# Perceiver-style stack with cross attention, state-space, attention and expert layers

A Trainium2 kernel in raw Bass, and a series of changes to it. Each change is traced through the code, then its result is given.

The cross attention first projects 16 context chunks on the PE. Query and key parts and values go through DRAM and return as `qm_stack`, `qe_stack`, `k_stack` and `v_grp` for `NG` = 8 groups of four heads. While `group_pass` issues the scores and value products of group g, it also issues the max matmuls of group g + 1 into `ps` banks 0 to 3; DVE reduces them in `max_pass`, and `max_turn` transposes the negated maxima into one row, which is copied to row `RS` = 96 of `qe_stack`. The scalar engine turns the scores in banks 4 and 5 into `probs`, and the value sums build up in banks 6 and 7. Counting semaphores order the engines, some of them preset with credits such as the 2 on `p_ready`, `mx_used` and `pv_done`.

## The inputs

The reference program's inputs, by name, type and shape:

~~~text
x: float32 [2, 256, 256]
ctx_512: float32 [2, 4096, 128]
L0_xattn_Wq: float32 [256, 256]
L0_xattn_Wkv: float32 [512, 128]
L0_xattn_Wo: float32 [256, 256]
L0_attn_conv_w: float32 [256, 1, 4]
L0_attn_conv_b: float32 [256]
L0_attn_A: float32 [256, 16]
L0_attn_Bp_w: float32 [16, 256]
L0_attn_Bp_b: float32 [16]
L0_attn_Cp_w: float32 [16, 256]
L0_attn_Cp_b: float32 [16]
L0_attn_D: float32 [256]
L0_attn_gate_w: float32 [256, 256]
L0_attn_gate_b: float32 [256]
L0_attn_out_w: float32 [256, 256]
L0_attn_out_b: float32 [256]
L0_attn_ln_g: float32 [256]
L0_attn_ln_b: float32 [256]
L0_ffn_w_freq_real: float32 [256, 256]
L0_ffn_w_freq_imag: float32 [256, 256]
L0_ffn_bias: float32 [256]
L1_xattn_Wq: float32 [256, 256]
L1_xattn_bq: float32 [256]
L1_xattn_Wk: float32 [128, 256]
L1_xattn_bk: float32 [256]
L1_xattn_Wv: float32 [128, 256]
L1_xattn_bv: float32 [256]
L1_attn_wq: float32 [256, 256]
L1_attn_bq: float32 [256]
L1_attn_wk: float32 [256, 256]
L1_attn_bk: float32 [256]
L1_attn_wv: float32 [256, 256]
L1_attn_bv: float32 [256]
L1_attn_wo: float32 [256, 256]
L1_attn_bo: float32 [256]
L1_ffn_W1: float32 [8, 1024, 256]
L1_ffn_W2: float32 [8, 256, 1024]
L1_ffn_Wr: float32 [8, 256]
~~~

## The kernel

This version passes the check below. Parts that the changes do not touch are left out, as marked.

~~~python
from contextlib import ExitStack
import numpy as np
import concourse.bass as bass
from concourse import mybir
F32 = mybir.dt.float32
F32R = mybir.dt.float32r
U32 = mybir.dt.uint32
ALU = mybir.AluOpType
ACT = mybir.ActivationFunctionType
AX = mybir.AxisListType
P = 128
B, L, D = 2, 256, 256
T = B * L
NT = T // P
QT = L // P
KF = D // P
S, LAT = 4096, 128
H, DH = 16, 16
SCALE = DH ** -0.5
EPS = 1e-5
NST, TAPS = 16, 4
E, F = 8, 1024
FT = F // P
TOPU = 5
HU = H * TOPU
GH = 4
NG = B * H // GH
KT = S // P
CK = 1024
NC = S // CK
PK = 512
NPC = B * S // PK
RB = 3 * DH
RS = 2 * RB
VW = GH * (DH + 1)
UNITS = 32
MAX_SLOTS = 84
TURN_SLOT = 29, 1
PRING = 4
ARENA = 11936
TURNS = {0: 1, 1: 2, 3: 3, 4: 4, 5: 5, 6: 6}
KST, VST = 16 * 2, 16
LOADQ, LOADK = 16 * 6, 16 * 3
VECS = ("L0_attn_conv_b", "L0_attn_D", "L0_attn_gate_b", "L1_xattn_bq", "L1_xattn_bk", "L1_attn_bq", "L1_attn_bk")
PACK = (("L0_attn_gate_w", D), ("L0_attn_out_w", D), ("L0_attn_Bp_w", NST), ("L0_attn_Cp_w", NST), ("L0_attn_Bp_w", NST),
        ("L0_attn_Cp_w", NST), ("L1_xattn_Wq", D), ("L1_xattn_Wk", LAT), ("L1_attn_wq", D), ("L1_attn_wk", D),
        ("L1_attn_wv", D), ("L1_attn_wo", D), ("L1_ffn_Wr", E), ("L0_attn_conv_w", TAPS), ("L0_attn_A", NST))
AS_IS = ("L1_xattn_Wq", "L0_attn_conv_w", "L0_attn_A")
ROWS = ("L0_attn_out_b", "L0_attn_ln_g", "L0_attn_ln_b", "L0_ffn_bias", "L1_xattn_bv", "L1_attn_bv", "L1_attn_bo",
        "L1_attn_bq")
def perceiver(nc, a):
    ctx = ExitStack()
    with ctx:
        def sb(name, shape, dt=F32):
            return ctx.enter_context(nc.sbuf_tensor(name, shape, dt))
        def sem(name):
            return ctx.enter_context(nc.semaphore(name))
        ps = ctx.enter_context(nc.psum_tensor("ps", [P, 8, 512], F32))
        def f32(v):
            return v.bitcast(F32)
        k_stack = sb("k_stack", [P, 2, 2, S], F32R)
        qm_stack = sb("qm_stack", [P, 2, 2, 2 * L], F32R)
        qe_stack = sb("qe_stack", [P, 2, 2, 2 * L], F32R)
        k_hi = sb("k_hi", [P, 2, 2, PK], F32R)
        k_lo = sb("k_lo", [P, 2, 2, PK], F32R)
# ... lines 66 to 72 left out
        ones_r = sb("ones_r", [1, P], F32R)
        q_hi = k_stack[:, 1, 0, 0:2 * T].rearrange("p (c t) -> p c t", c=2)
        q_lo = k_stack[:, 1, 0, 2 * T:4 * T].rearrange("p (c t) -> p c t", c=2)
        ident = sb("ident", [P, P])
        X = sb("X", [P, NT, D])
# ... lines 78 to 84 left out
        w_kv = sb("w_kv", [P, 2 * D])
        w_o = sb("w_o", [P, NG // B, D])
        w_all = sb("w_all", [P, KF, sum(n for _, n in PACK)])
        col = [0]
        def packed(*names):
            n = sum(w for _, w in names)
            v = w_all[:, :, col[0]:col[0] + n]
            col[0] += n
            return v
        w_gate, w_out, bc_w, w_q1, w_k1 = (packed(*PACK[i:j]) for i, j in ((0, 1), (1, 2), (2, 6), (6, 7), (7, 8)))
        w5 = [packed(PACK[i]) for i in range(8, 12)]
# ... lines 96 to 107 left out
        def carve(*shape):
            n = int(np.prod(shape))
            v = arena[:, off[0]:off[0] + n]
            off[0] += n
            assert off[0] <= ARENA, off[0]
            names = "abcd"[:len(shape)]
            if len(shape) == 1:
                return v
            return v.rearrange("p (%s) -> p %s" % (" ".join(names), " ".join(names)),
                               **{c: s for c, s in zip(names[1:], shape[1:])})
        v_grp = carve(2, KT, VW)
        probs = carve(PRING, 512)
        o_raw = carve(NG + 1, L)
        cx = carve(2, PK)
        v_stage = carve(2, NG // B, PK // P, VW)
        mxp = carve(8, NC)
        k_full = o_raw[:, 0:NG, :].rearrange("p g l -> p (g l)").rearrange("p (r k f) -> p r k f", r=2, k=2)
        off[0] = 0
        dft = carve(5, KF, D)
        wf = carve(2, KF, D)
        uf = carve(2, KF, D)
        assert off[0] <= 2 * KT * VW + PRING * 512 + (NG + 1) * L
        off[0] = 2 * KT * VW + PRING * 512 + (NG + 1) * L
        o_sum = carve(2, L)
        o_n = carve(NG, L)
        head_ones_t = sb("head_ones", [P, P])
        head_ones = head_ones_t[:, :]
# ... lines 135 to 148 left out
        ctxT = carve(S)
        ctxN = carve(KT, LAT)
        q1T = xn_T2
        qpT = carve(T)
# ... lines 153 to 186 left out
        w1, w2 = (carve(KF, F), w1_1), (w2_0, w2_1)
        parts6 = k_stack[:, :, :, :].rearrange("p a b k -> p (a b k)")
        def part6(i, par, n):
            lo = (4 * par + i) * KF * F
            return parts6[:, lo:lo + KF * F].rearrange("p (a b) -> p a b", a=n)
        w1_hi, w1_lo = ([part6(i, par, KF) for par in range(2)] for i in (0, 1))
        w2_hi, w2_lo = ([part6(i, par, FT) for par in range(2)] for i in (2, 3))
        stage1 = [v[:, :, :, :].rearrange("p a b k -> p (a b) k") for v in (qm_stack, qe_stack, k_hi, k_lo)]
        h_hi = [stage1[ft // 4][:, ft % 4, :] for ft in range(FT)]
        h_lo = [stage1[2 + ft // 4][:, ft % 4, :] for ft in range(FT)]
# ... lines 197 to 214 left out
        def flat6(v):
            return v.rearrange("p a b -> p (a b)")
        umask3 = sb("umask3", [HU, H, TOPU])
        umask = sb("umask", [HU, 8])
# ... lines 219 to 221 left out
        qd = nc.dram_tensor("q_parts", [2, NG, GH * DH, L], F32, kind="Internal").ap()
        kd = nc.dram_tensor("k_parts", [2, NG, GH * DH, S], F32, kind="Internal").ap()
        vd = nc.dram_tensor("v_parts", [NG, P, KT, VW], F32, kind="Internal").ap()
        sems = {}
        def s(name):
            if name not in sems:
                sems[name] = ctx.enter_context(nc.semaphore(name))
            return sems[name]
        block = ctx.enter_context(nc.Block())
        def scaled_rows(v, n):
            return v.unsqueeze(1).to_broadcast([P, n, D])
        @block.sync
        def _(sp):
# ... lines 235 to 242 left out
            def store_parts(b, nb, n, par):
                sp.wait_ge(s("kl_done"), 2 * n + 2)
                for i, part in enumerate((k_hi, k_lo)):
                    sp.dma_start(kd[i, 4 * b:4 * b + 4, :, bass.ds(nb * PK, PK)].rearrange(
                        "(c g) r k -> (g r) c k", g=2), f32(part[:, par, :, :])).then_inc(s(f"k_out{par}"), 16)
                sp.wait_ge(s("v_done"), 2 * n + 2 + 2)
                sp.dma_start(vd[4 * b:4 * b + 4, :, bass.ds(nb * 4, 4), :].rearrange("g p k v -> p g k v"),
                             v_stage[:, par, :, :, :]).then_inc(s(f"v_out{par}"), 16)
            def load_q(buf, name, g, par):
                for ab in range(2):
                    for blk, hl in enumerate((0, 0, 1)):
                        r = blk * 2 * DH + ab * DH
                        src = qd[hl, bass.ds(g, 1)].rearrange("g (r a d) q -> d (g r) a q", a=2, d=DH)[:, :, ab, :]
                        sp.dma_start(f32(buf[r:r + DH, par, :, ab * L:(ab + 1) * L]), src).then_inc(s(f"{name}{par}"), 16)
            def load_k(g, par, c):
                for blk, hl in enumerate((0, 1, 0)):
                    src = kd[hl, bass.ds(g, 1), :, c * CK:(c + 1) * CK].rearrange("g (r d) k -> d (g r) k", d=2 * DH)
                    sp.dma_start(f32(k_stack[blk * 2 * DH:(blk + 1) * 2 * DH, par, :, c * CK:(c + 1) * CK]), src
                                 ).then_inc(s(f"ks_in{par}{c}"), 16)
            def load_v(g, par):
                sp.dma_start(v_grp[:, par, :, :], vd[bass.ds(g, 1)].rearrange("g p k v -> p (g k) v")
                             ).then_inc(s(f"vs_in{par}"), 16)
            def chunk_traffic(b, nb, par, last=False):
                n = b * NPC // B + nb
                if not last:
                    sp.wait_ge(s("kv_ready"), 4 * n + 4)
                    load_ctx(n + 2, par)
                store_parts(b, nb, n, par)
            for n in range(NPC):
                b, nb, par = n // (NPC // B), n % (NPC // B), n % 2
                store_parts(b, nb, n, par)
                if n == 2:
                    sp.wait_ge(s("q_hi_ready"), KF)
                    sp.wait_ge(s("q_lo_ready"), KF)
                    for i, part in enumerate((q_hi, q_lo)):
                        for bb in range(B):
                            sp.dma_start(qd[i, 4 * bb:4 * bb + 4].rearrange("(c g) r q -> (g r) c q", g=2),
                                         f32(part[:, :, bb * L:(bb + 1) * L])).then_inc(s("q_out"), 16)
                elif n == 3:
                    sp.wait_ge(s("q_out"), 16 * 2 * B)
                    sp.wait_ge(s("q_zero"), 1)
                    load_q(qm_stack, "qm_in", 0, 0)
                if n in (3, 5, 7, 9):
                    c = (n - 3) // 2
                    for p2 in range(2):
                        sp.wait_ge(s(f"k_out{p2}"), KST * (c + 2))
                    load_k(0, 0, c)
                elif n == 11:
                    for p2 in range(2):
                        sp.wait_ge(s(f"v_out{p2}"), VST * (NC + 1))
                    sp.wait_ge(s("dft_done"), 1)
                    sp.wait_ge(s("q_zero"), 2)
                    load_q(qe_stack, "qe_in", 0, 0)
                    load_v(0, 0)
                elif n == 12:
                    load_q(qm_stack, "qm_in", 1, 1)
                elif n in (13, 14):
                    load_k(1, 1, n - 13)
            for c in range(2, NC):
                load_k(1, 1, c)
            load_q(qe_stack, "qe_in", 1, 1)
            load_v(1, 1)
            for par in range(2):
                sp.wait_ge(s(f"k_out{par}"), KST * (NPC // 2 + 1))
                sp.wait_ge(s(f"v_out{par}"), VST * (NPC // 2 + 1))
            with sp.Fori(0, NG // 2 - 1) as i:
                for par in range(2):
                    g = i * 2 + par
                    sp.wait_ge(s("mx_ready"), (g + 1) * UNITS)
                    load_q(qm_stack, "qm_in", g + 2, par)
                    for c in range(NC):
                        sp.wait_ge(s("s_ready"), 2 * KT * g + 2 * (KT // NC) * (c + 1))
                        load_k(g + 2, par, c)
                    load_q(qe_stack, "qe_in", g + 2, par)
                    sp.wait_ge(s("pv_done"), KT * (g + 1) + 2)
                    load_v(g + 2, par)
            for b in range(B):
# ... lines 320 to 325 left out
            def load_w1(e, par):
                sp.dma_start(w1[par].unsqueeze(1), a["w1T"][bass.ds(e, 1)].rearrange("e (c p) f -> p e c f", p=P)
                             ).then_inc(s(f"w1_in{par}"), 16)
            def load_w2(e, par):
                sp.dma_start(w2[par].unsqueeze(1), a["w2T"][bass.ds(e, 1)].rearrange("e (c p) d -> p e c d", p=P)
                             ).then_inc(s(f"w2_in{par}"), 16)
# ... lines 332 to 350 left out
            def step(ins):
                steps[0] += 1
                ins.then_inc(s("pool_step"), 1)
                pool.wait_ge(s("pool_step"), steps[0])
            def rstd_of(k):
                pool.wait_ge(s("ln_var"), k + 1)
                pool.tensor_tensor(rstd[:, :], mv[:, :, 1], minus_half[:, :], ALU.pow).then_inc(s("ln_rstd"), 1)
            def onezero(view, conds, fill=0.0):
                step(pool.memset(view, 1.0))
                for op, base, pat, mul in conds:
                    step(pool.affine_select(out=view, in_=view, compare_op=op, fill=fill, base=base,
                                            pattern=pat, channel_multiplier=mul))
# ... lines 363 to 412 left out
            def w1_low(e, par):
                pool.wait_ge(s("w1_hi_ready"), e + 1)
                pool.tensor_tensor(flat6(w1_lo[par]), flat6(w1[par]), f32(flat6(w1_hi[par])), ALU.subtract
                                   ).then_inc(s("w1_split"), 1)
            def w2_low(e, par):
                pool.wait_ge(s("w2_hi_ready"), e + 1)
                pool.tensor_tensor(flat6(w2_lo[par]), flat6(w2[par]), f32(flat6(w2_hi[par])), ALU.subtract
                                   ).then_inc(s("w2_split"), 1)
# ... lines 421 to 444 left out
        def _(act):
            act.sem_inc(s("v_done"), 2)
            act.sem_inc(s("k_copied"), 2)
            act.sem_inc(s("p_ready"), 2)
            act.sem_inc(s("o_evac"), 1)
            act.sem_inc(s("hs_ready"), 4)
# ... lines 451 to 453 left out
            def xnT_0(k):
                act.wait_ge(s("ln_tr"), TURNS[k])
                act.activation(xnT[:, 0, :], ps[:, 6, :], ACT.Copy).then_inc(s("lnT_a"), 1)
            def project_out(n, par, turn, more=True):
                act.wait_ge(s(f"k_out{par}"), KST * (turn + 1))
                for k in range(2):
                    act.wait_ge(s("kv_ready"), 4 * n + k + 1)
                    act.activation(k_hi[:, par, k, :], ps[:, 4 + k, :], ACT.Copy)
                    act.activation(k_full[:, par, k, :], ps[:, 4 + k, :], ACT.Copy).then_inc(s("k_copied"), 1)
                act.wait_ge(s(f"v_out{par}"), VST * (turn + 1))
                for k in range(2):
                    act.wait_ge(s("kv_ready"), 4 * n + k + 3)
                    for kk in range(2):
                        dst = v_stage[:, par, :, 2 * k + kk, :].rearrange("p g (j v) -> p g j v", v=DH + 1)
                        src = ps[:, 6 + k, kk * D:(kk + 1) * D].rearrange("p (g j v) -> p g j v", g=4, j=GH)
                        ins = act.activation(dst[:, :, :, 0:DH], src, ACT.Copy)
                    ins.then_inc(s("v_done"), 1)
                    if k == 1 and more:
                        act.dma_start(cx[:, par, :], a["ctxT"][:, bass.ds((n + 2) * PK, PK)]
                                      ).then_inc(s(f"cx_in{par}"), 16)
            act.wait_ge(s("v_ones"), 1)
            for n in range(2):
                project_out(n, n, 0)
            act.wait_ge(s("ln_tr"), 1)
            act.activation(xnT[:, 0, :], ps[:, 2, :], ACT.Copy).then_inc(s("lnT_a"), 1)
            for c in range(KF):
                act.wait_ge(s("q_ready"), c + 1)
                act.activation(q_hi[:, c, :], ps[:, c, :], ACT.Copy).then_inc(s("q_hi_ready"), 1)
            project_out(2, 0, 1)
            act.wait_ge(s("uf_ready"), 1)
            act.activation(uf[:, :, :, :].rearrange("p a b c -> p (a b c)"),
                           ps[:, 0:2, :].rearrange("p a b -> p (a b)"), ACT.Copy).then_inc(s("uf_done"), 1)
            project_out(3, 1, 1)
            with act.Fori(1, NPC // 4 - 1) as i:
                for u4 in range(4):
                    project_out(4 * i + u4, u4 % 2, 2 * i + u4 // 2)
            for n in range(NPC - 4, NPC):
                project_out(n, n % 2, n // 2, more=n + 2 < NPC)
            act.dma_start(w_all[:, :, :], a["packed"].rearrange("(c p) n -> p c n", p=P)).then_inc(s("w_in"), 16)
            act.dma_start(w_v1[:, :], a["wv1"]).then_inc(s("w_in"), 16)
            act.dma_start(bc_b[:, :], a["bc_b"]).then_inc(s("w_in"), 16)
            act.dma_start(vecs[:, :, :], a["vecs"]).then_inc(s("w_in"), 16)
            act.dma_start(rows[:, :, :], a["rows"].unsqueeze(0).to_broadcast([P, len(ROWS), D])
                          ).then_inc(s("w_in"), 16)
            def exp_pass(g, par):
                for st in range(KT):
                    for bk in range(2):
                        act.wait_ge(s("s_ready"), 2 * KT * g + 2 * st + bk + 1)
                        act.wait_ge(s("pv_done"), KT * g + st + 1)
                        act.activation(probs[:, (2 * st + bk) % PRING, :], ps[:, 4 + bk, :], ACT.Exp,
                                       scale=SCALE).then_inc(s("p_ready"), 1)
                    if st == 2:
                        act.wait_ge(s("pv_done"), KT * g + 2)
                        act.activation(o_raw[:, bass.ds(g, 1), :], ps[:, 7 - par, 0:L].unsqueeze(1),
                                       ACT.Copy).then_inc(s("o_evac"), 1)
            act.wait_ge(s("kl_done"), 2 * NPC)
            act.wait_ge(s("pv_zero"), 1)
            with act.Fori(0, NG // 2 - 1) as i:
                for par in range(2):
                    exp_pass(2 * i + par, par)
            for par in range(2):
                exp_pass(NG - 2 + par, par)
            act.wait_ge(s("pv_done"), KT * NG + 2)
            act.activation(o_raw[:, NG, :], ps[:, 7, 0:L], ACT.Copy).then_inc(s("o_evac"), 1)
            act.wait_ge(s("w_in"), 16 * 5)
            act.activation(a_dec[:, :, :], a_log[:, :, :], ACT.Exp).then_inc(s("act_step"), 1)
            act.wait_ge(s("act_step"), 1)
            act.activation(a_dec[:, :, :], a_dec[:, :, :], ACT.Exp, scale=-1.0).then_inc(s("a_dec_ready"), 1)
            xnT_0(1)
            for c in range(KF):
                act.wait_ge(s("conv_ready"), c + 1)
                act.activation(u[:, c, :], conv[:, c, :], ACT.Silu).then_inc(s("u_ready"), 1)
            for c in range(KF):
                act.wait_ge(s("gate_mm"), c + 1)
                act.activation(gate[:, c, :], ps[:, c, :], ACT.Silu, bias=vecs[:, GB, c:c + 1]
                               ).then_inc(s("gate_ready"), 1)
            for n in range(NST):
                act.wait_ge(s("c_ready"), n + 1)
                if n >= 2:
                    act.wait_ge(s("hc_ready"), 2 * (n - 1))
                act.activation(c_bc[:, n % 2, :], ps[:, 2 + n % 2, :], ACT.Copy).then_inc(s("c_bc_ready"), 1)
            xnT_0(3)
            def w1_high(e, par, i):
                act.wait_ge(s(f"w1_in{par}"), 16 * (i + 1))
                act.activation(flat6(w1_hi[par]), flat6(w1[par]), ACT.Copy).then_inc(s("w1_hi_ready"), 1)
            def w2_high(e, par, i):
                act.wait_ge(s(f"w2_in{par}"), 16 * (i + 1))
                act.activation(flat6(w2_hi[par]), flat6(w2[par]), ACT.Copy).then_inc(s("w2_hi_ready"), 1)
            xnT_0(4)
            for c in range(KF):
# ... lines 544 to 575 left out
            def expert(e, between):
                for ft in range(FT):
                    act.wait_ge(s("hm_ready"), FT * e + ft + 1)
                    act.wait_ge(s("h_split"), FT * e + ft + 1)
                    act.activation(h_f[:, ft % 4, :], ps[:, ft % 4, :], ACT.Silu).then_inc(s("hs_ready"), 1)
                    if ft in between:
                        between[ft]()
            def w2_next(e, par, i):
                act.wait_ge(s("y_ready"), e)
                w2_high(e + 1, 1 - par, i)
# ... lines 586 to 593 left out
        def _(pe):
            def mm(out, lhsT, rhs, start=True, stop=True):
                return pe.matmul(out, lhsT, rhs, start=start, stop=stop, skip_group_check=True)
            pe.sem_inc(s("pv_done"), 2)
            def transpose_xn(k, bank=6):
                pe.wait_ge(s("ln_xn"), TURNS[k])
                for c in range(KF):
                    for j in range(NT):
                        ins = pe.transpose(ps[:, bank + c, j * P:(j + 1) * P], xn[:, j, c * P:(c + 1) * P], ident[:, :])
                ins.then_inc(s("ln_tr"), 1)
                pe.wait_ge(s("lnT_a"), TURNS[k])
                pe.wait_ge(s("lnT_d"), TURNS[k])
# ... lines 606 to 629 left out
            for m in range(4):
                project(0, 1, m)
            pe.wait_ge(s("dft_in"), 32)
            pe.wait_ge(s("q_hi_ready"), KF)
            pe.wait_ge(s("q_lo_ready"), KF)
            terms = (((0, 0), (1, 2)), ((0, 1), (1, 0)))
            for r in range(2):
                for m in range(KF):
                    n = 0
                    for wi, ti in terms[r]:
                        for c in range(KF):
                            ins = mm(ps[:, r, m * D:(m + 1) * D], wf[:, wi, c, m * P:(m + 1) * P], dft[:, ti, c, :],
                                     n == 0, n == 3)
                            n += 1
            ins.then_inc(s("uf_ready"), 1)
            for m in range(4):
                project(1, 1, m)
            pe.wait_ge(s("uf_done"), 1)
            for m in range(KF):
                n = 0
                for r in range(2):
                    for c in range(KF):
                        ins = mm(ps[:, 2, m * D:(m + 1) * D], dft[:, 3 + r, c, m * P:(m + 1) * P], uf[:, r, c, :],
                                 n == 0, n == 3)
                        n += 1
            ins.then_inc(s("m_mm"), 1)
            def max_half(g, par, k):
                un, hf = k // 2, k % 2
                c, j, qt = un // 8, (un % 8) // 2, un % 2
                if k == 0:
                    pe.wait_ge(s(f"qm_in{par}"), LOADQ * grp(g, par))
                if k % 16 == 0:
                    pe.wait_ge(s(f"ks_in{par}{c}"), LOADK * grp(g, par))
                if k == 0 and not (isinstance(g, int) and g == 0):
                    pe.wait_ge(s("nm_row"), g)
                if hf == 0:
                    pe.wait_ge(s("mx_used"), UNITS * g + un + 1)
                q0 = (j % 2) * L + qt * P
                k0 = c * CK + hf * 512
                ins = mm(ps[:, 2 * (un % 2) + hf, :], qm_stack[0:RS, par, j // 2, q0:q0 + P],
                         k_stack[0:RS, par, j // 2, k0:k0 + 512])
                if hf == 1:
                    ins.then_inc(s("mx_ready"), 1)
            def grp(g, par):
                if isinstance(g, int):
                    return g // 2 + 1
                return loads[0]
            loads = [None]
            def max_turn(g):
                pe.wait_ge(s("nm_ready"), g + 1)
                for c in range(8):
                    ins = mm(ps[0:1, c // 4, (c % 4) * P:(c % 4 + 1) * P], nm_t[:, c:c + 1], ident_r[:, :])
                ins.then_inc(s("nmt_ready"), 1)
            def scores(g, par, st, bk):
                if st == 0 and bk == 0:
                    pe.wait_ge(s(f"qe_in{par}"), LOADQ * grp(g, par))
                    pe.wait_ge(s("nm_row"), (g + 1))
                pe.wait_ge(s("p_ready"), 2 * KT * g + 2 * st + bk + 1)
                mm(ps[:, 4 + bk, :], k_stack[0:RS + 1, par, bk, st * P:(st + 1) * P], qe_stack[0:RS + 1, par, bk, :]
                   ).then_inc(s("s_ready"), 1)
            def values(g, par, st):
                if st == 0:
                    pe.wait_ge(s(f"vs_in{par}"), 16 * grp(g, par))
                    pe.wait_ge(s("o_evac"), g + 1)
                pe.wait_ge(s("p_ready"), 2 * KT * g + 2 * st + 4)
                for j in range(GH):
                    ins = mm(ps[32 * j:32 * j + DH + 1, 6 + par, 0:L],
                             v_grp[:, par, st, j * (DH + 1):(j + 1) * (DH + 1)],
                             probs[:, (2 * st + j // 2) % PRING, (j % 2) * L:(j % 2 + 1) * L], st == 0, st == KT - 1)
                ins.then_inc(s("pv_done"), 1)
            def halves_at(st, slot):
                return [k for k in range(2 * UNITS) if k * MAX_SLOTS // (2 * UNITS) == 3 * st + slot]
            def group_pass(g, par, following, load_now, load_next):
                def max_part(st, slot):
                    if following:
                        loads[0] = load_next
                        for k in halves_at(st, slot):
                            max_half(g + 1, 1 - par, k)
                        if (st, slot) == TURN_SLOT:
                            max_turn(g + 1)
                def scores_part(st, bk):
                    if st + 1 < KT:
                        loads[0] = load_now
                        scores(g, par, st + 1, bk)
                    elif following:
                        loads[0] = load_next
                        scores(g + 1, 1 - par, 0, bk)
                for st in range(KT):
                    scores_part(st, 0)
                    max_part(st, 0)
                    scores_part(st, 1)
                    max_part(st, 1)
                    loads[0] = load_now
                    values(g, par, st)
                    max_part(st, 2)
            un = 0
            for n in range(4, NPC):
                for m in range(4):
                    project(n % 2, n // 2, m)
                    if n >= 5 and m >= 1 and un < UNITS:
                        if un == 0:
                            pe.wait_ge(s("m_ready"), 1)
                        max_half(0, 0, 2 * un)
                        max_half(0, 0, 2 * un + 1)
                        un += 1
            max_turn(0)
            pe.wait_ge(s("k_copied"), 2 * NPC + 2)
            pe.wait_ge(s("v_done"), 2 * NPC + 2)
            pe.wait_ge(s("pv_zero"), 1)
            pe.wait_ge(s("ones_rows"), 2)
            for bk in range(2):
                scores(0, 0, 0, bk)
            with pe.Fori(0, NG // 2 - 1) as i:
                group_pass(2 * i, 0, True, i + 1, i + 1)
                group_pass(2 * i + 1, 1, True, i + 1, i + 2)
            group_pass(NG - 2, 0, True, NG // 2, NG // 2)
            group_pass(NG - 1, 1, False, NG // 2, NG // 2)
            pe.wait_ge(s("o_evac"), NG + 2)
            pe.wait_ge(s("masks_ready"), 1)
            for g in range(NG):
                if g >= 2:
                    pe.wait_ge(s("o_norm"), g - 1)
                mm(ps[:, g % 2, 0:L], head_ones, o_raw[:, g + 1, :]).then_inc(s("o_sums"), 1)
            pe.wait_ge(s("wo_in"), 16 * GH)
            for j in range(NT):
                b = j // QT
                pe.wait_ge(s("o_norm"), 4 * (b + 1))
                for g in range(4):
                    ins = mm(ps[:, 2 + j // 2, (j % 2) * D:(j % 2 + 1) * D], o_n[:, 4 * b + g, (j % 2) * P:(j % 2 + 1) * P],
                             w_o[:, g, :], g == 0, g == 3)
            ins.then_inc(s("y1_ready"), 1)
            transpose_xn(1)
            pe.wait_ge(s("w_in"), 16 * 5)
            for m in range(KF):
                for c in range(KF):
                    ins = mm(ps[:, m, :], w_gate[:, c, m * P:(m + 1) * P], xnT[:, c, :], c == 0, c == KF - 1)
                ins.then_inc(s("gate_mm"), 1)
            pe.wait_ge(s("u_ready"), KF)
# ... lines 768 to 772 left out
            def add_states(n):
                for c in range(KF):
                    k = KF * n + c
                    pe.wait_ge(s("hc_ready"), k + 1)
                    mm(ps[:, 4 + c, :], ident[:, :], hc[:, k % 4, :], n == 0, n == NST - 1).then_inc(s("hc_used"), 1)
# ... lines 778 to 815 left out
            for b in range(B):
                pe.wait_ge(s("c4_in"), 32 * (b + 1))
                for un in range(8):
                    k = b * 8 + un
                    qt, c = un // 4, un % 4
                    if k >= 2:
                        pe.wait_ge(s("mx4_used"), k - 1)
                    if b and un < 2:
                        pe.wait_ge(s("p4_ready"), 8 * b)
                    for hf in range(2):
                        ins = mm(ps[:, 4 + 2 * (k % 2) + hf, :], qpT[:, b * L + qt * P:b * L + (qt + 1) * P],
                                 ctxT[:, c * CK + hf * 512:c * CK + (hf + 1) * 512])
                    ins.then_inc(s("mx4_ready"), 1)
                pe.wait_ge(s("nm4_cols"), b + 1)
# ... lines 830 to 833 left out
                def scores4(un):
                    k = b * 8 + un
                    if un >= 2:
                        pe.wait_ge(s("p4_ready"), k - 1)
                    for t in range(4):
                        kt = 4 * un + t
                        o = ps[:, 4 + 2 * (k % 2) + t // 2, (t % 2) * L:(t % 2 + 1) * L]
                        mm(o, ctxT[:, kt * P:(kt + 1) * P], qpT[:, b * L:(b + 1) * L], True, False)
                        ins = mm(o, ones_r[:, :], nm4[:, :], False, True)
                    ins.then_inc(s("s4_ready"), 1)
                def values4(un):
                    k = b * 8 + un
                    pe.wait_ge(s("p4_ready"), k + 1)
                    for t in range(4):
                        kt = 4 * un + t
                        ins = mm(ps[:, 0, 0:L], ctxN[:, kt, :], p4[:, k % 2, t * L:(t + 1) * L], kt == 0, kt == KT - 1)
                    ins.then_inc(s("av4_done"), 1)
                scores4(0)
# ... lines 852 to 942 left out
            with pe.Fori(0, E // 2) as i:
                for par in range(2):
# ... lines 945 to 956 left out
                    for ft in range(FT):
                        pe.wait_ge(s("h_split"), FT * e + ft + 1 + 4)
                        for j in range(NT):
                            n = 0
                            for v, w in ((h_hi, w2_hi), (h_hi, w2_lo), (h_lo, w2_hi)):
                                ins = mm(ps[:, 4 + j, 0:D], v[ft][:, j * P:(j + 1) * P], w[par][:, ft, :],
                                         ft == 0 and n == 0, ft == FT - 1 and n == 2)
                                n += 1
                    ins.then_inc(s("y_ready"), 1)
        @block.vector
        def _(dve):
            steps = [0]
            def step(ins):
                steps[0] += 1
                ins.then_inc(s("dve_step"), 1)
                dve.wait_ge(s("dve_step"), steps[0])
            dve.sem_inc(s("mx_used"), 2)
            dve.sem_inc(s("y_used"), NT)
            dve.sem_inc(s("h_split"), 4)
            def tiles(bank):
                return ps[:, bank:bank + 2, :].rearrange("p a (b d) -> p (a b) d", d=D)
            def layernorm(k, src, transposed=True):
                for j in range(NT):
                    ins = dve.bn_stats(stats[:, j, :], src[:, j, :])
# ... lines 981 to 986 left out
                for j in range(NT):
                    ins = dve.tensor_scalar(xn[:, j, :], src[:, j, :], mv[:, j, 0:1], rstd[:, j:j + 1],
                                            ALU.subtract, ALU.mult)
                if not transposed:
                    step(ins)
                    return
                ins.then_inc(s("ln_xn"), 1)
            def xnT_1(k):
                dve.wait_ge(s("ln_tr"), TURNS[k])
                dve.tensor_copy(xnT[:, 1, :], ps[:, 7, :]).then_inc(s("lnT_d"), 1)
            dve.memset(v_stage, 1.0).then_inc(s("v_ones"), 1)
            dve.wait_ge(s("x_in"), 16)
            layernorm(0, X)
            dve.memset(f32(qm_stack[:, :, :, :]), 0.0).then_inc(s("q_zero"), 1)
            dve.wait_ge(s("ln_tr"), 1)
            dve.tensor_copy(xnT[:, 1, :], ps[:, 3, :]).then_inc(s("lnT_d"), 1)
            for c in range(KF):
                dve.wait_ge(s("q_hi_ready"), c + 1)
                dve.tensor_tensor(q_lo[:, c, :], ps[:, c, :], f32(q_hi[:, c, :]), ALU.subtract
                                  ).then_inc(s("q_lo_ready"), 1)
            dve.memset(f32(qe_stack[:, :, :, :]), 0.0).then_inc(s("q_zero"), 1)
            dve.memset(w_o[:, :, :], 0.0).then_inc(s("wo_zero"), 1)
            dve.memset(f32(k_stack[RS:RS + 1, 0, :, :]), 1.0).then_inc(s("ones_rows"), 1)
            dve.wait_ge(s("q_out"), 16 * 2 * B)
            dve.memset(f32(k_stack[RS:RS + 1, 1, :, :]), 1.0).then_inc(s("ones_rows"), 1)
            dve.wait_ge(s("m_mm"), 1)
            dve.tensor_copy(m_dft[:, :, :].rearrange("p a b -> p (a b)"), ps[:, 2, :]).then_inc(s("m_ready"), 1)
            dve.wait_ge(s("m_ready"), 1)
            dve.sem_inc(s("dft_done"), 1)
            def max_pass(g, par):
                for un in range(UNITS):
                    c, j, qt = un // 8, (un % 8) // 2, un % 2
                    dve.wait_ge(s("mx_ready"), UNITS * g + un + 1)
                    dve.tensor_reduce(mxp[:, 2 * j + qt, c:c + 1],
                                      ps[:, 2 * (un % 2):2 * (un % 2) + 2, :].rearrange("p a b -> p (a b)"),
                                      AX.X, ALU.max).then_inc(s("mx_used"), 1)
                dve.wait_ge(s("mx_used"), UNITS * (g + 1) + 2)
                dve.tensor_reduce(nm_t[:, :], mxp, AX.X, ALU.max, negate=True).then_inc(s("nm_ready"), 1)
                dve.wait_ge(s("nmt_ready"), g + 1)
                dve.tensor_copy(qe_stack[RS:RS + 1, par, :, :], ps[0:1, 0:2, :]).then_inc(s("nm_row"), 1)
            dve.wait_ge(s("q_zero"), 2)
            max_pass(0, 0)
            dve.wait_ge(s("v_done"), 2 * NPC + 2)
            dve.memset(ps[:, 6:8, 0:L], 0.0).then_inc(s("pv_zero"), 1)
            with dve.Fori(0, NG // 2 - 1) as i:
                for par in range(2):
                    max_pass(2 * i + par + 1, 1 - par)
            max_pass(NG - 1, 1)
            for g in range(NG):
                dve.wait_ge(s("o_sums"), g + 1)
                step(dve.reciprocal(o_sum[:, g % 2, :], ps[:, g % 2, 0:L]))
                dve.tensor_tensor(o_n[:, g, :], o_raw[:, g + 1, :], o_sum[:, g % 2, :], ALU.mult
                                  ).then_inc(s("o_norm"), 1)
            dve.wait_ge(s("y1_ready"), 1)
            step(dve.tensor_tensor(X[:, :, :], X[:, :, :], tiles(2), ALU.add))
            layernorm(1, X)
            for c in range(KF):
                step(dve.memset(xpad[:, c, :, 0:TAPS - 1], 0.0))
            dve.wait_ge(s("ln_tr"), 2)
            xnT_1(1)
            dve.wait_ge(s("lnT_d"), 2)
            dve.wait_ge(s("lnT_a"), 2)
            dve.wait_ge(s("w_in"), 16 * 5)
            for c in range(KF):
                step(dve.tensor_copy(xpad[:, c, :, TAPS - 1:], xnT[:, c, :].rearrange("p (b l) -> p b l", b=B)))
                cv = conv[:, c, :].rearrange("p (b l) -> p b l", b=B)
# ... lines 1053 to 1101 left out
            def add_rows(i):
                step(dve.tensor_tensor(X[:, :, :], X[:, :, :], scaled_rows(rows[:, i, :], NT), ALU.add))
# ... lines 1104 to 1252 left out
_LAYOUT = {
# ... lines 1254 to 1263 left out
def dft_tables():
    k = np.arange(D)
    w = 2 * np.pi * ((k[:, None] * k[None, :]) % D) / D
    c, sn = np.cos(w), np.sin(w)
    return np.stack([c, sn, -sn, c / D, sn / D]).astype(np.float32)
def kernel(**inputs):
    import concourse.bacc as _bacc
# ... lines 1271 to 1285 left out
    for name, v in arrays.items():
        a[name[3:]] = nc.dram_tensor(name, v.shape, mybir.dt.from_np(v.dtype), kind="ExternalInput").ap()
    a["out"] = nc.dram_tensor("out", (T, D), F32, kind="ExternalOutput").ap()
    perceiver(nc, a)
    r = _run(nc, [arrays], core_ids=[0])
    return r.results[0]["out"].reshape(B, L, D)
~~~

## The check

Each version is built for the chip and then run in the instruction-level simulator with its race detector on. The run must end, and the outputs must be finite and agree with the reference within bounds. A version can fail by a data race (a PSUM bank conflict among them), a semaphore race, a deadlock, NaN or inf, wrong values, a read of memory that it has not written, or a refusal by the build. The simulator fills memory that was never written with NaN and refuses most reads of bytes that still belong to an earlier tile.

## Change 1, to the kernel above

~~~diff
--- before.py
+++ after.py
@@ -1023,7 +1023,7 @@
                 dve.wait_ge(s("mx_used"), UNITS * (g + 1) + 2)
                 dve.tensor_reduce(nm_t[:, :], mxp, AX.X, ALU.max, negate=True).then_inc(s("nm_ready"), 1)
                 dve.wait_ge(s("nmt_ready"), g + 1)
-                dve.tensor_copy(qe_stack[RS:RS + 1, par, :, :], ps[0:1, 0:2, :]).then_inc(s("nm_row"), 1)
+                dve.tensor_copy(qe_stack[RS:RS + 1, par, 0, :], ps[0:1, 0, :]).then_inc(s("nm_row"), 1)
             dve.wait_ge(s("q_zero"), 2)
             max_pass(0, 0)
             dve.wait_ge(s("v_done"), 2 * NPC + 2)
~~~

The `nm_row` copy in `max_pass` now moves only bank 0 of the max row from `ps` into `qe_stack`, instead of banks 0 and 1. Two things are to be checked: whether row `RS` of `qe_stack[:, par, 1, :]` holds the value that `scores` needs at `bk == 1`, and whether `nm_row` still covers every read of `ps` banks 0 and 1 before `max_half` overwrites them.

At `bk == 1` the matmul contracts 97 rows, and row 96 of `k_stack` is ones. `dve.memset(f32(qe_stack[:, :, :, :]), 0.0)` writes row 96 of `qe_stack`, DVE waits for `q_zero` at 2 before `max_pass(0, 0)`, and `load_q` fills rows `r:r + DH` with `r` at most 80, so rows 0 to 95. The row therefore holds 0.0, and heads 2 and 3 of each group reach Exp unshifted. Their sums and normalisers use the same `probs`, through the ones column that `v_stage` keeps, so a shift cancels in the division. The shift guards range alone: at `SCALE` = 0.25, Exp leaves fp32 near a score of 354, an average product of 22 on each of 16 channels. The printed lines do not bound the scores; the pass rests on their staying below this, as ordinary attention scores do.

DVE's reductions of bank 1 precede `nm_ready`, hence `max_turn`. After it the copy reads bank 0 and raises `nm_row`, once per group as before. `max_half` at `k == 0` waits `pe.wait_ge(s("nm_row"), g)`, which needs the copies of groups 0 to g − 1. Banks 0 and 1 are overwritten only after those reads.

Verdict: it passes the check.

Result: the version passed the check.

## Change 2, on top of change 1

~~~diff
--- before.py
+++ after.py
@@ -34,8 +34,8 @@
 RS = 2 * RB
 VW = GH * (DH + 1)
 UNITS = 32
-MAX_SLOTS = 84
-TURN_SLOT = 29, 1
+MAX_SLOTS = 88
+TURN_SLOT = 30, 1
 PRING = 4
 ARENA = 11936
 TURNS = {0: 1, 1: 2, 3: 3, 4: 4, 5: 5, 6: 6}
@@ -495,24 +495,31 @@
             act.dma_start(vecs[:, :, :], a["vecs"]).then_inc(s("w_in"), 16)
             act.dma_start(rows[:, :, :], a["rows"].unsqueeze(0).to_broadcast([P, len(ROWS), D])
                           ).then_inc(s("w_in"), 16)
-            def exp_pass(g, par):
+            def max_row(g, par):
+                act.wait_ge(s("nmt_ready"), g + 1)
+                act.activation(qe_stack[RS:RS + 1, par, 1, :], ps[0:1, 1, :], ACT.Copy).then_inc(s("nm_row_b"), 1)
+            def exp_pass(g, par, following=True):
                 for st in range(KT):
                     for bk in range(2):
                         act.wait_ge(s("s_ready"), 2 * KT * g + 2 * st + bk + 1)
                         act.wait_ge(s("pv_done"), KT * g + st + 1)
                         act.activation(probs[:, (2 * st + bk) % PRING, :], ps[:, 4 + bk, :], ACT.Exp,
                                        scale=SCALE).then_inc(s("p_ready"), 1)
+                    if st == TURN_SLOT[0] and following:
+                        max_row(g + 1, 1 - par)
                     if st == 2:
                         act.wait_ge(s("pv_done"), KT * g + 2)
                         act.activation(o_raw[:, bass.ds(g, 1), :], ps[:, 7 - par, 0:L].unsqueeze(1),
                                        ACT.Copy).then_inc(s("o_evac"), 1)
+            act.wait_ge(s("q_zero"), 2)
+            max_row(0, 0)
             act.wait_ge(s("kl_done"), 2 * NPC)
             act.wait_ge(s("pv_zero"), 1)
             with act.Fori(0, NG // 2 - 1) as i:
                 for par in range(2):
                     exp_pass(2 * i + par, par)
             for par in range(2):
-                exp_pass(NG - 2 + par, par)
+                exp_pass(NG - 2 + par, par, par == 0)
             act.wait_ge(s("pv_done"), KT * NG + 2)
             act.activation(o_raw[:, NG, :], ps[:, 7, 0:L], ACT.Copy).then_inc(s("o_evac"), 1)
             act.wait_ge(s("w_in"), 16 * 5)
@@ -662,6 +669,7 @@
                     pe.wait_ge(s(f"ks_in{par}{c}"), LOADK * grp(g, par))
                 if k == 0 and not (isinstance(g, int) and g == 0):
                     pe.wait_ge(s("nm_row"), g)
+                    pe.wait_ge(s("nm_row_b"), g)
                 if hf == 0:
                     pe.wait_ge(s("mx_used"), UNITS * g + un + 1)
                 q0 = (j % 2) * L + qt * P
~~~

The scalar engine gains `max_row`, which copies bank 1 of the max row and signals `nm_row_b`, `max_half` waits on that semaphore, and `MAX_SLOTS` and `TURN_SLOT` move later. Two things are to be checked: whether the `nmt_ready` wait inside `exp_pass` can always be met, and whether each `max_row` write to `qe_stack` is ordered before the `scores` matmul that reads it at `bk == 1`.

The last half falls at slot 63 · 88 // 64 = 86 and `max_turn(g + 1)` at 3 · 30 + 1 = 91. Ahead of it the PE issues `scores(g, par, 31, 1)`, whose `p_ready` wait, less the 2 preset credits, asks for 62 Exps of the group: those through `st` 30. ACT issues all 62 before `max_row`. `nm_ready` needs only reductions of units already issued, so the `nmt_ready` wait can be met.

For the first group, ACT runs `max_row(0, 0)` behind every `project_out`, and `nm_row_b` reports its write to `qe_stack[RS:RS + 1, par, 1, :]`. After `max_turn(0)` the PE waits for `k_copied`, `v_done`, `pv_zero` and `ones_rows`; what ACT adds there comes from its presets and from `project_out`, all ahead of `max_row`. `nm_row` reports DVE's copy for bank 0. At `bk == 1` the last wait is `p_ready` at 2, already met by `act.sem_inc(s("p_ready"), 2)`.

`nm_row_b` is waited for in `max_half` alone. The matmul of `scores(0, 0, 0, 1)` reads row 96 with nothing ordering it after ACT's write, so key tile 0 can miss the shift that later tiles get.

Verdict: it fails with a data race.

Result: the version failed with a data race.

~~~text
RaceCondition: Single-core race (core 0)
READ(qe_stack) without proper synchronization with prior op WRITE(qe_stack) which is Activation instruction #154, but this READ is only synchronized with Activation instructions through #148.
Prior Instruction I-1057 : ACT Activation wait:S[nmt_ready]>=1 out=[dt.float32r@qe_stack_set+197120:[[2048, 1], [1, 512]]] in=[dt.float32@ps_set+512:[[4096, 1], [1, 512]], 0, 1, 0] func=ActivationFunctionType.Copy  update:S[nm_row_b]++1
Current Instruction I-2989 :  PE Matmult wait:S[p_ready]>=2 out=[dt.float32@ps_set+2560:[[4096, 128], [1, 512]]] in=[dt.float32r@qe_stack_set+512:[[2048, 97], [1, 512]], dt.float32r@k_stack_set+4096:[[16384, 97], [1, 128]]] start_tensor_calc=True stop_tensor_calc=True tile_size=(128, 128) tile_position=(0, 0)  update:S[s_ready]++1
~~~

## Change 3, to the kernel above

~~~diff
--- before.py
+++ after.py
@@ -34,8 +34,6 @@
 RS = 2 * RB
 VW = GH * (DH + 1)
 UNITS = 32
-MAX_SLOTS = 84
-TURN_SLOT = 29, 1
 PRING = 4
 ARENA = 11936
 TURNS = {0: 1, 1: 2, 3: 3, 4: 4, 5: 5, 6: 6}
@@ -653,23 +651,21 @@
                                  n == 0, n == 3)
                         n += 1
             ins.then_inc(s("m_mm"), 1)
-            def max_half(g, par, k):
-                un, hf = k // 2, k % 2
+            def max_unit(g, par, un):
                 c, j, qt = un // 8, (un % 8) // 2, un % 2
-                if k == 0:
+                if un == 0:
                     pe.wait_ge(s(f"qm_in{par}"), LOADQ * grp(g, par))
-                if k % 16 == 0:
+                if un % 8 == 0:
                     pe.wait_ge(s(f"ks_in{par}{c}"), LOADK * grp(g, par))
-                if k == 0 and not (isinstance(g, int) and g == 0):
+                if un == 0 and not (isinstance(g, int) and g == 0):
                     pe.wait_ge(s("nm_row"), g)
-                if hf == 0:
-                    pe.wait_ge(s("mx_used"), UNITS * g + un + 1)
+                pe.wait_ge(s("mx_used"), UNITS * g + un + 1)
                 q0 = (j % 2) * L + qt * P
-                k0 = c * CK + hf * 512
-                ins = mm(ps[:, 2 * (un % 2) + hf, :], qm_stack[0:RS, par, j // 2, q0:q0 + P],
-                         k_stack[0:RS, par, j // 2, k0:k0 + 512])
-                if hf == 1:
-                    ins.then_inc(s("mx_ready"), 1)
+                for hf in range(2):
+                    k0 = c * CK + hf * 512
+                    ins = mm(ps[:, 2 * (un % 2) + hf, :], qm_stack[0:RS, par, j // 2, q0:q0 + P],
+                             k_stack[0:RS, par, j // 2, k0:k0 + 512])
+                ins.then_inc(s("mx_ready"), 1)
             def grp(g, par):
                 if isinstance(g, int):
                     return g // 2 + 1
@@ -680,13 +676,17 @@
                 for c in range(8):
                     ins = mm(ps[0:1, c // 4, (c % 4) * P:(c % 4 + 1) * P], nm_t[:, c:c + 1], ident_r[:, :])
                 ins.then_inc(s("nmt_ready"), 1)
-            def scores(g, par, st, bk):
-                if st == 0 and bk == 0:
+            def scores(g, par, st):
+                if st == 0:
                     pe.wait_ge(s(f"qe_in{par}"), LOADQ * grp(g, par))
-                    pe.wait_ge(s("nm_row"), (g + 1))
-                pe.wait_ge(s("p_ready"), 2 * KT * g + 2 * st + bk + 1)
-                mm(ps[:, 4 + bk, :], k_stack[0:RS + 1, par, bk, st * P:(st + 1) * P], qe_stack[0:RS + 1, par, bk, :]
-                   ).then_inc(s("s_ready"), 1)
+                    pe.wait_ge(s("nm_row"), g + 1)
+                for bk in range(2):
+                    pe.wait_ge(s("p_ready"), 2 * KT * g + 2 * st + bk + 1)
+                    for ab in range(2):
+                        ins = mm(ps[:, 4 + bk, ab * L:(ab + 1) * L],
+                                 k_stack[0:RS + 1, par, bk, st * P:(st + 1) * P],
+                                 qe_stack[0:RS + 1, par, bk, ab * L:(ab + 1) * L])
+                    ins.then_inc(s("s_ready"), 1)
             def values(g, par, st):
                 if st == 0:
                     pe.wait_ge(s(f"vs_in{par}"), 16 * grp(g, par))
@@ -697,31 +697,26 @@
                              v_grp[:, par, st, j * (DH + 1):(j + 1) * (DH + 1)],
                              probs[:, (2 * st + j // 2) % PRING, (j % 2) * L:(j % 2 + 1) * L], st == 0, st == KT - 1)
                 ins.then_inc(s("pv_done"), 1)
-            def halves_at(st, slot):
-                return [k for k in range(2 * UNITS) if k * MAX_SLOTS // (2 * UNITS) == 3 * st + slot]
+            def units_at(st):
+                lo = min(UNITS, (st * UNITS + 27) // 28)
+                hi = min(UNITS, ((st + 1) * UNITS + 27) // 28)
+                return range(lo, hi)
             def group_pass(g, par, following, load_now, load_next):
-                def max_part(st, slot):
+                for st in range(KT):
+                    if st + 1 < KT:
+                        loads[0] = load_now
+                        scores(g, par, st + 1)
+                    elif following:
+                        loads[0] = load_next
+                        scores(g + 1, 1 - par, 0)
                     if following:
                         loads[0] = load_next
-                        for k in halves_at(st, slot):
-                            max_half(g + 1, 1 - par, k)
-                        if (st, slot) == TURN_SLOT:
-                            max_turn(g + 1)
-                def scores_part(st, bk):
-                    if st + 1 < KT:
-                        loads[0] = load_now
-                        scores(g, par, st + 1, bk)
-                    elif following:
-                        loads[0] = load_next
-                        scores(g + 1, 1 - par, 0, bk)
-                for st in range(KT):
-                    scores_part(st, 0)
-                    max_part(st, 0)
-                    scores_part(st, 1)
-                    max_part(st, 1)
+                        for un in units_at(st):
+                            max_unit(g + 1, 1 - par, un)
+                            if un == UNITS - 1:
+                                max_turn(g + 1)
                     loads[0] = load_now
                     values(g, par, st)
-                    max_part(st, 2)
             un = 0
             for n in range(4, NPC):
                 for m in range(4):
@@ -729,16 +724,14 @@
                     if n >= 5 and m >= 1 and un < UNITS:
                         if un == 0:
                             pe.wait_ge(s("m_ready"), 1)
-                        max_half(0, 0, 2 * un)
-                        max_half(0, 0, 2 * un + 1)
+                        max_unit(0, 0, un)
                         un += 1
             max_turn(0)
             pe.wait_ge(s("k_copied"), 2 * NPC + 2)
             pe.wait_ge(s("v_done"), 2 * NPC + 2)
             pe.wait_ge(s("pv_zero"), 1)
             pe.wait_ge(s("ones_rows"), 2)
-            for bk in range(2):
-                scores(0, 0, 0, bk)
+            scores(0, 0, 0)
             with pe.Fori(0, NG // 2 - 1) as i:
                 group_pass(2 * i, 0, True, i + 1, i + 1)
                 group_pass(2 * i + 1, 1, True, i + 1, i + 2)
~~~

Max matmuls are issued as whole units by `max_unit` and `units_at`, `max_turn` follows the last unit, and `scores` handles both banks per call with two matmuls each. Two things are to be checked: whether `units_at` yields every unit once and in order before `max_turn`, and whether both halves of `ps[:, 4 + bk, :]` are intact when `s_ready` is raised.

In `units_at`, `hi` at `st` is the same expression as `lo` at `st + 1`, so the ranges join without gap or overlap. `lo` at 0 is 27 // 28 = 0, `hi` at 27 is 923 // 28 = 32, and from `st` 28 both are 32. Units 0 to 31 therefore come once and in order, and `max_turn` follows unit 31 at `st` 27, before `scores(g + 1, 1 - par, 0)` at `st` 31 waits for its `nm_row`. `mx_used` has 2 preset credits, so unit `un` waits for the reduction of unit `un` − 2, the previous user of its bank pair.

Each score bank gets columns 0 to 255 and then 256 to 511, each with `start=True`. The Trainium skill's PSUM page says such a start clears the bank's written bits, not its data, and neither half accumulates, so the first half stays. The TensorE page has matmuls complete in program order, so `s_ready` on the second covers both. The `p_ready` wait of each `bk` asks for the Exp that last read that bank, from `st` − 1, whose scores are already issued.

Verdict: it passes the check.

Result: the version passed the check.

## Change 4, to the kernel above

~~~diff
--- before.py
+++ after.py
@@ -34,8 +34,8 @@
 RS = 2 * RB
 VW = GH * (DH + 1)
 UNITS = 32
-MAX_SLOTS = 84
-TURN_SLOT = 29, 1
+MAX_SLOTS = 86
+TURN_SLOT = 29, 2
 PRING = 4
 ARENA = 11936
 TURNS = {0: 1, 1: 2, 3: 3, 4: 4, 5: 5, 6: 6}
@@ -495,24 +495,31 @@
             act.dma_start(vecs[:, :, :], a["vecs"]).then_inc(s("w_in"), 16)
             act.dma_start(rows[:, :, :], a["rows"].unsqueeze(0).to_broadcast([P, len(ROWS), D])
                           ).then_inc(s("w_in"), 16)
-            def exp_pass(g, par):
+            def max_row(g, par):
+                act.wait_ge(s("nmt_ready"), g + 1)
+                act.activation(qe_stack[RS:RS + 1, par, 1, :], ps[0:1, 1, :], ACT.Copy).then_inc(s("nm_row_b"), 1)
+            def exp_pass(g, par, following=True):
                 for st in range(KT):
                     for bk in range(2):
                         act.wait_ge(s("s_ready"), 2 * KT * g + 2 * st + bk + 1)
                         act.wait_ge(s("pv_done"), KT * g + st + 1)
                         act.activation(probs[:, (2 * st + bk) % PRING, :], ps[:, 4 + bk, :], ACT.Exp,
                                        scale=SCALE).then_inc(s("p_ready"), 1)
+                    if st == TURN_SLOT[0] and following:
+                        max_row(g + 1, 1 - par)
                     if st == 2:
                         act.wait_ge(s("pv_done"), KT * g + 2)
                         act.activation(o_raw[:, bass.ds(g, 1), :], ps[:, 7 - par, 0:L].unsqueeze(1),
                                        ACT.Copy).then_inc(s("o_evac"), 1)
+            act.wait_ge(s("q_zero"), 2)
+            max_row(0, 0)
             act.wait_ge(s("kl_done"), 2 * NPC)
             act.wait_ge(s("pv_zero"), 1)
             with act.Fori(0, NG // 2 - 1) as i:
                 for par in range(2):
                     exp_pass(2 * i + par, par)
             for par in range(2):
-                exp_pass(NG - 2 + par, par)
+                exp_pass(NG - 2 + par, par, par == 0)
             act.wait_ge(s("pv_done"), KT * NG + 2)
             act.activation(o_raw[:, NG, :], ps[:, 7, 0:L], ACT.Copy).then_inc(s("o_evac"), 1)
             act.wait_ge(s("w_in"), 16 * 5)
@@ -662,6 +669,7 @@
                     pe.wait_ge(s(f"ks_in{par}{c}"), LOADK * grp(g, par))
                 if k == 0 and not (isinstance(g, int) and g == 0):
                     pe.wait_ge(s("nm_row"), g)
+                    pe.wait_ge(s("nm_row_b"), g)
                 if hf == 0:
                     pe.wait_ge(s("mx_used"), UNITS * g + un + 1)
                 q0 = (j % 2) * L + qt * P
@@ -684,6 +692,8 @@
                 if st == 0 and bk == 0:
                     pe.wait_ge(s(f"qe_in{par}"), LOADQ * grp(g, par))
                     pe.wait_ge(s("nm_row"), (g + 1))
+                if st == 0 and bk == 1:
+                    pe.wait_ge(s("nm_row_b"), g + 1)
                 pe.wait_ge(s("p_ready"), 2 * KT * g + 2 * st + bk + 1)
                 mm(ps[:, 4 + bk, :], k_stack[0:RS + 1, par, bk, st * P:(st + 1) * P], qe_stack[0:RS + 1, par, bk, :]
                    ).then_inc(s("s_ready"), 1)
~~~

The scalar engine gains `max_row`, copying bank 1 of the max row and signalling `nm_row_b`; `max_half` and `scores` wait on it, and `MAX_SLOTS` and `TURN_SLOT` change. Two things are to be checked: whether `max_row` and the copy in `max_pass` are kept apart on `ps` bank 1 and `qe_stack`, and whether the `nmt_ready` wait in `exp_pass` can be met with the new `TURN_SLOT`.

`max_turn` writes `ps[0:1, 0:2, :]` and raises `nmt_ready`. In `max_pass`, DVE waits for `nmt_ready` at g + 1 and copies `ps[0:1, 0:2, :]`, so it reads banks 0 and 1. `max_row` on ACT waits for the same count and reads `ps[0:1, 1, :]`. DVE announces its copy by `nm_row`, ACT by `nm_row_b`, and both are waited for only on the PE. For group 0, ACT's other wait, `q_zero` at 2, lies before the whole `max_pass`. One increment releases both engines onto bank 1, partition 0, with nothing between them. The Trainium skill's PSUM page makes two engines on one bank and quadrant an error, two reads included, with wrong data on the chip. Both also write `qe_stack[RS:RS + 1, par, 1, :]` unordered; each copy reads `ps` before it writes, so the bank is met first.

The `nmt_ready` wait itself can be met: `max_turn` at slot 3 · 29 + 2 = 89 follows the last half at 63 · 86 // 64 = 84, and `values(g, par, 29)` before it needs 60 Exps, which ACT issues ahead of `max_row`.

Verdict: it fails with a data race.

Result: the version failed with a data race.

~~~text
PsumBankConflict: PSUM bank conflict (core 0): Activation READ(ps) and the earlier DVE READ(ps) both use PSUM bank 1, partitions 0-31, and nothing orders them: the earlier instruction is DVE instruction #57 and engine Activation is only synchronized with DVE instructions through #56. Two engines may not access one 2048-byte PSUM bank within the same 32-partition quadrant at the same time, reads included and whether or not their bytes overlap (here partitions 0-0 on DVE and 0-0 on Activation): the bank is one single-ported RAM per partition and the hardware does not arbitrate. On trn2 the NEFF runs to completion and NRT reports TRAINIUM_NC_ERROR_TYPE_PSUM_COLLISION (NRT_EXEC_COMPLETED_WITH_ERR, code 1004), a colliding read can return corrupted data and a colliding Activation or DVE write is mostly dropped; measured for every pairing of a PE write, an Activation read or write and a DVE read or write in one block, clean across quadrants and across banks. Order the two with a semaphore wait, or put them on different banks. (neuron-cc's scheduler fences such pairs, in a pass concourse does not run; Tile serializes the accesses to each PSUM bank.)
[cut]
~~~

## Change 5, on top of change 1

~~~diff
--- before.py
+++ after.py
@@ -495,24 +495,31 @@
             act.dma_start(vecs[:, :, :], a["vecs"]).then_inc(s("w_in"), 16)
             act.dma_start(rows[:, :, :], a["rows"].unsqueeze(0).to_broadcast([P, len(ROWS), D])
                           ).then_inc(s("w_in"), 16)
-            def exp_pass(g, par):
+            def max_row(g, par):
+                act.wait_ge(s("nmt_ready"), g + 1)
+                act.activation(qe_stack[RS:RS + 1, par, 1, :], ps[0:1, 1, :], ACT.Copy).then_inc(s("nm_row_b"), 1)
+            def exp_pass(g, par, following=True):
                 for st in range(KT):
                     for bk in range(2):
                         act.wait_ge(s("s_ready"), 2 * KT * g + 2 * st + bk + 1)
                         act.wait_ge(s("pv_done"), KT * g + st + 1)
                         act.activation(probs[:, (2 * st + bk) % PRING, :], ps[:, 4 + bk, :], ACT.Exp,
                                        scale=SCALE).then_inc(s("p_ready"), 1)
+                    if st == TURN_SLOT[0] and following:
+                        max_row(g + 1, 1 - par)
                     if st == 2:
                         act.wait_ge(s("pv_done"), KT * g + 2)
                         act.activation(o_raw[:, bass.ds(g, 1), :], ps[:, 7 - par, 0:L].unsqueeze(1),
                                        ACT.Copy).then_inc(s("o_evac"), 1)
+            act.wait_ge(s("q_zero"), 2)
+            max_row(0, 0)
             act.wait_ge(s("kl_done"), 2 * NPC)
             act.wait_ge(s("pv_zero"), 1)
             with act.Fori(0, NG // 2 - 1) as i:
                 for par in range(2):
                     exp_pass(2 * i + par, par)
             for par in range(2):
-                exp_pass(NG - 2 + par, par)
+                exp_pass(NG - 2 + par, par, par == 0)
             act.wait_ge(s("pv_done"), KT * NG + 2)
             act.activation(o_raw[:, NG, :], ps[:, 7, 0:L], ACT.Copy).then_inc(s("o_evac"), 1)
             act.wait_ge(s("w_in"), 16 * 5)
@@ -662,6 +669,7 @@
                     pe.wait_ge(s(f"ks_in{par}{c}"), LOADK * grp(g, par))
                 if k == 0 and not (isinstance(g, int) and g == 0):
                     pe.wait_ge(s("nm_row"), g)
+                    pe.wait_ge(s("nm_row_b"), g)
                 if hf == 0:
                     pe.wait_ge(s("mx_used"), UNITS * g + un + 1)
                 q0 = (j % 2) * L + qt * P
@@ -684,6 +692,8 @@
                 if st == 0 and bk == 0:
                     pe.wait_ge(s(f"qe_in{par}"), LOADQ * grp(g, par))
                     pe.wait_ge(s("nm_row"), (g + 1))
+                if st == 0 and bk == 1:
+                    pe.wait_ge(s("nm_row_b"), g + 1)
                 pe.wait_ge(s("p_ready"), 2 * KT * g + 2 * st + bk + 1)
                 mm(ps[:, 4 + bk, :], k_stack[0:RS + 1, par, bk, st * P:(st + 1) * P], qe_stack[0:RS + 1, par, bk, :]
                    ).then_inc(s("s_ready"), 1)
~~~

The scalar engine gains `max_row`, which copies bank 1 of the max row into `qe_stack` and signals `nm_row_b`, and `max_half` and `scores` wait on that semaphore. Two things are to be checked: whether the `nmt_ready` wait in `exp_pass` can be met before `max_turn` needs anything later from the scalar engine, and whether the `nm_row_b` counts order every access to `ps` bank 1 and its `qe_stack` row.

`max_turn(g + 1)` sits at slot 3 · 29 + 1 = 88, after the last half at 63 · 84 // 64 = 82. The PE's preceding `scores(g, par, 30, 1)` asks `p_ready` for 62 in the group, 60 beyond the 2 preset credits: the Exps through `st` 29, all issued by ACT before `max_row`. `values(g, par, 29)` comes after `max_turn`, and `nm_ready` needs only DVE's reductions of units already issued. For group 0 every `project_out` precedes `max_row(0, 0)`. Eight `max_turn` calls face eight `max_row` calls, since the last `exp_pass` gets `par == 0` as False.

`max_row` of group g brings `nm_row_b` to g + 1. `scores` at `st == 0 and bk == 1` waits for g + 1, so row 96 is written before its first read. `max_half` at `k == 0` waits for `nm_row_b` at g, so bank 1 is read before the next group overwrites it. DVE's copy reads bank 0 only, and its reductions of bank 1 precede `nm_ready`. The row's older readers, scores of group g − 2, precede `max_turn(g)` on the PE, whose matmuls complete in order, and `q_zero` at 2 covers the memset.

Verdict: it passes the check.

Result: the version passed the check.

## Change 6, to the kernel above

~~~diff
--- before.py
+++ after.py
@@ -685,8 +685,11 @@
                     pe.wait_ge(s(f"qe_in{par}"), LOADQ * grp(g, par))
                     pe.wait_ge(s("nm_row"), (g + 1))
                 pe.wait_ge(s("p_ready"), 2 * KT * g + 2 * st + bk + 1)
-                mm(ps[:, 4 + bk, :], k_stack[0:RS + 1, par, bk, st * P:(st + 1) * P], qe_stack[0:RS + 1, par, bk, :]
-                   ).then_inc(s("s_ready"), 1)
+                for ab in range(2):
+                    ins = mm(ps[:, 4 + bk, ab * L:(ab + 1) * L],
+                             k_stack[0:RS + 1, par, bk, st * P:(st + 1) * P],
+                             qe_stack[0:RS + 1, par, bk, ab * L:(ab + 1) * L])
+                ins.then_inc(s("s_ready"), 1)
             def values(g, par, st):
                 if st == 0:
                     pe.wait_ge(s(f"vs_in{par}"), 16 * grp(g, par))
~~~

Each matmul in `scores` is split into two matmuls over `L` columns each, both writing the same `ps` bank, with `s_ready` raised by the second. Two things are to be checked: whether the first half of `ps[:, 4 + bk, :]` keeps its data through the second matmul with `start=True`, and whether `s_ready` on the second matmul implies that the first has finished.

The two matmuls write `ps[:, 4 + bk, ab * L:(ab + 1) * L]`: columns 0 to 255, then 256 to 511 of one 512-column fp32 bank. `mm` defaults to `start=True`, and the Trainium skill's PSUM page says that such a first matmul clears the written bits of the whole bank, not the data. The second matmul addresses none of the first one's columns, and no matmul adds to the first half afterwards, since the next tile in this bank also starts afresh. The first half keeps its data. Each output column depends only on its own column of `qe_stack`, with the same `k_stack` tile, so the values are unchanged.

`ins` after the loop is the `ab` = 1 matmul, and it alone increments `s_ready`: one per `(st, bk)`, as `exp_pass` counts with `2 * KT * g + 2 * st + bk + 1`. The TensorE page of the skill states that matmuls start and complete in program order, so this increment implies the first has landed. The `p_ready` wait stands ahead of both, and asks for the Exp of `st` − 1 on the same bank, so neither half overwrites unread scores.

Verdict: it passes the check.

Result: the version passed the check.
